# A change to a kernel

A Trainium2 kernel in Tile for eight cores. Each change is traced through the code before it is run; then its result is given, and at the end why.

## The inputs

From the reference program:

~~~python
kernel_name = 'mk_macaron_d1_jaxref_r8_fdc081'
_drawn_inputs = setup_float32
def setup_float32(seed: int=0):
    np.random.seed(seed)
    _w = jnp.asarray
    def _L0_attn_setup():
        import jax, jax.numpy as jnp
        import numpy as np
        EMBED_DIM = 128
        NUM_HEADS = 16
        HEAD_DIM = EMBED_DIM // NUM_HEADS
        MASKED = True
        key = jax.random.key(0)
        ks = jax.random.split(key, 9)
        B, S, E = (4, 256, EMBED_DIM)
        sc = 1.0 / np.sqrt(E)
        return {'x': jax.random.normal(ks[0], (B, S, E), jnp.float32), 'wq': jax.random.normal(ks[1], (E, E), jnp.float32) * sc, 'bq': jax.random.normal(ks[2], (E,), jnp.float32) * 0.02, 'wk': jax.random.normal(ks[3], (E, E), jnp.float32) * sc, 'bk': jax.random.normal(ks[4], (E,), jnp.float32) * 0.02, 'wv': jax.random.normal(ks[5], (E, E), jnp.float32) * sc, 'bv': jax.random.normal(ks[6], (E,), jnp.float32) * 0.02, 'wo': jax.random.normal(ks[7], (E, E), jnp.float32) * sc, 'bo': jax.random.normal(ks[8], (E,), jnp.float32) * 0.02}
    _L0_attn_in = _L0_attn_setup()
    def _L0_ffn_setup():
        import jax, jax.numpy as jnp
        import numpy as np
        N_EXP = 8
        TOP_K = 2
        CAPACITY_FACTOR = 1.25
        key = jax.random.key(0)
        ks = jax.random.split(key, 5)
        B, T, D = (4, 128, 128)
        H = 4 * D
        E = N_EXP
        x = jax.random.normal(ks[0], (B, T, D), jnp.float32)
        gate_w = jax.random.normal(ks[1], (D, E), jnp.float32) * 0.02
        c_fc = jax.random.normal(ks[2], (E, D, H), jnp.float32) * 0.02
        fc_bias = jnp.zeros((E, 1, H), jnp.float32)
        c_proj = jax.random.normal(ks[3], (E, H, D), jnp.float32) * 0.02
        proj_bias = jnp.zeros((E, 1, D), jnp.float32)
        return dict(x=x, gate_w=gate_w, c_fc=c_fc, fc_bias=fc_bias, c_proj=c_proj, proj_bias=proj_bias)
    _L0_ffn_in = _L0_ffn_setup()
    _d = {'L0_attn_x': _L0_attn_in['x'], 'L0_attn_wq': _L0_attn_in['wq'], 'L0_attn_bq': _L0_attn_in['bq'], 'L0_attn_wk': _L0_attn_in['wk'], 'L0_attn_bk': _L0_attn_in['bk'], 'L0_attn_wv': _L0_attn_in['wv'], 'L0_attn_bv': _L0_attn_in['bv'], 'L0_attn_wo': _L0_attn_in['wo'], 'L0_attn_bo': _L0_attn_in['bo'], 'L0_ffn_gate_w': _L0_ffn_in['gate_w'], 'L0_ffn_c_fc': _L0_ffn_in['c_fc'], 'L0_ffn_fc_bias': _L0_ffn_in['fc_bias'], 'L0_ffn_c_proj': _L0_ffn_in['c_proj'], 'L0_ffn_proj_bias': _L0_ffn_in['proj_bias']}
    _x0 = _d['L0_attn_x']
    _d['L0_attn_x'] = jax.random.normal(jax.random.fold_in(jax.random.key(0), 1), (4, 1024, 128), dtype=_x0.dtype)
    del _x0
    return _d
def setup_float32(seed=0):
    import zlib
    import numpy as np
    out = dict(_drawn_inputs(seed))
    spreads = {'L0_ffn_fc_bias': (0.0, 0.452), 'L0_ffn_proj_bias': (0.0, 0.1)}
    factors = {'L0_attn_bq': 8.0, 'L0_attn_bk': 8.0, 'L0_attn_bo': 2.694}
    for name, (base, spread) in spreads.items():
        noise = np.random.default_rng([zlib.crc32(name.encode()), seed]).standard_normal(out[name].shape)
        drawn = base * np.exp(spread * noise) if base else spread * noise
        out[name] = jnp.asarray(drawn.astype(out[name].dtype))
    for name, factor in factors.items():
        out[name] = (out[name] * factor).astype(out[name].dtype)
    return out
def setup_inputs():
    return {k: jnp.asarray(v).astype(jnp.bfloat16) for k, v in setup_float32(0).items()}
~~~

## The kernel

This version passes the check below.

~~~python
import numpy as np
import ml_dtypes
import concourse.bass as bass
import concourse.tile as tile
from concourse import mybir
from concourse.kernels.custom_comms.operand import DstId, remote_transfer
from concourse.kernels.custom_comms.subchip_allgather import plan
from concourse.libnrt import PhysicalAddress, get_dma_mask_from_physical
BF = mybir.dt.bfloat16
F32 = mybir.dt.float32
AF = mybir.ActivationFunctionType
ALU = mybir.AluOpType
AX = mybir.AxisListType
CHIP = [list(range(8))]
CAP = 1280.0
EPS = 1e-5
SCALE = float(1.0 / np.sqrt(8.0))
LIM = 40.0 * 40.0 * 8.0
def input_shard_spec():
    return {"L0_attn_x": (("core_a", "core_b"), None, None)}
def _consts():
    bf = ml_dtypes.bfloat16
    i = np.arange(128)
    c = np.arange(64)
    per = np.zeros((8, 128, 64 + 128 + 8), np.float32)
    big = float(ml_dtypes.finfo(bf).max)
    for r in range(8):
        p, b = r % 2, r // 2
        m = np.zeros((128, 64), np.float32)
        m[:64] = c[:64, None] <= c[None, :]
        m[64:] = c[:64, None] <= c[None, :] - 1 + p
        per[r, :, 0:64] = m * big
        per[r, :, 64:192] = i[:, None] < i[None, :] + p
        per[r, :, 192:200] = (np.arange(8) // 2 < b)[None, :]
    sh = np.zeros((128, 128 * 3 + 4 + 16), np.float32)
    sh[:, 0:128] = np.eye(128)
    sh[:, 128:256] = np.eye(128)
    sh[127, 128:256] -= 1.0
    sh[:, 256:384] = i[:, None] < i[None, :]
    sh[:, 384:388] = i[:, None] // 8 % 4 == np.arange(4)[None, :]
    sh[:, 388:404] = i[:, None] // 8 == np.arange(16)[None, :]
    return per.astype(bf), sh.astype(bf)
def kernel(tc, ins, outs):
    from contextlib import ExitStack
    with ExitStack() as st:
        _kernel(tc, ins, outs[0], st)
def _kernel(tc, ins, out, st):
    from contextlib import ExitStack
    nc = tc.nc
    v, s, t, g = nc.vector, nc.scalar, nc.tensor, nc.gpsimd
    P = 128
    HALF = ((0, 1), (2, 3))
    per_np, sh_np = _consts()
    per_d = nc.inline_tensor(per_np, name="percore")
    sh_d = nc.inline_tensor(sh_np, name="shconst")
    pid = nc.sync.partition_id()
    vpid = v.partition_id()
    cp = st.enter_context(tc.sbuf_pool(name="cp", bufs=1))
    GA = cp.tile([P, 8, 64], BF, name="GA")
    GB = [cp.tile([P, 8, 32], BF, name=f"GB{h}") for h in (0, 1)]
    ko = [cp.tile([P, 2, 256], BF, name=f"ko{h}") for h in (0, 1)]
    every = [cp.tile([P, 2, 8, 128], BF, name=f"every{h}") for h in (0, 1)]
    cc = st.enter_context(
        tc.collective(replica_groups=CHIP, shared_outs=[x[:] for x in (GA, *GB, *ko, *every)], sems=9))
    wk = st.enter_context(tc.sbuf_pool(name="wk", bufs=2))
    ps = st.enter_context(tc.psum_pool(name="ps", bufs=1))
    st.enter_context(tc.manual_schedule())
    turn = {"big": 0, "bank": 0, "esp": 0}
    def big(nm, n=2):
        k = turn["big"] % n
        turn["big"] = k + 1
        return ps.tile([P, 2, 512], F32, name=nm, tag=f"d{k}", offset=4096 * k)
    def single(nm, k, shape=(P, 512), dt=F32):
        return ps.tile(list(shape), dt, name=nm, tag=f"b{k}", offset=2048 * k)
    def bank(nm, k=None):
        if k is None:
            k = 4 + turn["bank"]
            turn["bank"] ^= 1
        return single(nm, k, (P, 2, 2, 128))
    def small(nm, shape=(P, 512), dt=F32, tag="small"):
        return single(nm, {"cx": 6, "small": 7}[tag], shape, dt)
    xf = [cp.tile([P, 2, 2, 128], BF, name=f"xf{h}") for h in (0, 1)]
    def load_x(h):
        nc.sync.dma_start(
            out=xf[h][:], in_=ins["L0_attn_x"][0, 512 * h : 512 * h + 512].rearrange("(j i q) d -> i j q d", j=2, i=128, q=2))
    load_x(0)
    sh = cp.tile([P, 404], BF, name="sh")
    W1r = [cp.tile([P, 2, 512], BF, name=f"w1r{k}") for k in range(4)]
    W1 = cp.tile([P, 8, 512], BF, name="w1")
    W2 = [cp.tile([P, 2, 4, 128], BF, name=f"w2_{k}") for k in range(4)]
    gw = cp.tile([P, 8], BF, name="gw")
    per = cp.tile([P, 200], BF, name="per")
    b2 = cp.tile([P, 128], BF, name="b2")
    bcol = cp.tile([P, 3], BF, name="bcol")
    bo2 = cp.tile([P, 128], BF, name="bo2")
    borow = cp.tile([1, 128], BF, name="borow")
    wraw = cp.tile([P, 4, 128], BF, name="wraw")
    def load_w1(q, k):
        q.dma_start(out=W1r[k][:], in_=ins["L0_ffn_c_fc"][2 * k : 2 * k + 2].rearrange("e d h -> d e h"))
    rb = cp.tile([P, 6, 512], BF, name="rb")
    def load_row(q, k):
        q.dma_start(
            out=rb[:, 2 * k - 2 : 2 * k, :],
            in_=ins["L0_ffn_c_fc"][2 * k : 2 * k + 2, 127:128, :].rearrange("e o h -> o e h").to_broadcast([P, 2, 512]))
    s.dma_start(out=sh[:], in_=sh_d[:, :])
    load_w1(nc.sync, 0)
    s.dma_start(out=W1[127:128, :, :], in_=ins["L0_ffn_fc_bias"][:, :, :].rearrange("e o h -> o e h"))
    load_x(1)
    s.dma_start(out=gw[:], in_=ins["L0_ffn_gate_w"][:, :])
    load_w1(nc.sync, 1)
    load_row(nc.sync, 1)
    load_w1(nc.sync, 2)
    load_row(nc.sync, 2)
    def load_w2(k):
        nc.sync.dma_start(
            out=W2[k][:], in_=ins["L0_ffn_c_proj"][2 * k : 2 * k + 2].rearrange("e (p c) d -> p e c d", c=4))
    load_w2(0)
    load_w1(nc.sync, 3)
    load_row(nc.sync, 3)
    nc.sync.dma_start(out=per[:], in_=per_d[bass.ds(pid, 1), :, :].rearrange("o p f -> (o p) f"))
    load_w2(1)
    ident, drop, tri, hmask = sh[:, 0:128], sh[:, 128:256], sh[:, 256:384], sh[:, 384:388]
    hsum = sh[:, 388:404]
    cmask, ptri, earl = per[:, 0:64], per[:, 64:192], per[:, 192:200]
    warm = cp.tile([P, 2], F32, name="warm")
    g.memset(warm[:], 0.0)
    mhalf = cp.tile([P, 2], F32, name="mhalf")
    g.memset(mhalf[:], -0.5)
    iota8 = cp.tile([P, 8], F32, name="iota8")
    g.iota(iota8[:], pattern=[[1, 8]], base=0, channel_multiplier=0, allow_small_or_imprecise_dtypes=True)
    s.activation(out=warm[:, 1:2], in_=warm[:, 0:1], func=AF.Gelu)
    gwf = cp.tile([P, 8], BF, name="gwf")
    zeros = cp.tile([P, 512], BF, name="zeros")
    v.memset(zeros[:], 0.0)
    def keep_warm(n, bk=7):
        held["idle"] = idle = single("idle", bk)
        for k in range(n):
            t.matmul(idle[:], lhsT=zeros[:, 0:128], rhs=zeros[:], start=True, stop=True)
    held = {}
    keep_warm(7, 5)
    fxT = [cp.tile([P, 256], BF, name=f"fxT{h}") for h in (0, 1)]
    for h in (0, 1):
        v.memset(fxT[h][:], 1.0)
    ones = cp.tile([P, 128], BF, name="ones")
    v.memset(ones[:], 1.0)
    wb = cp.tile([P, 4, 128], BF, name="wb")
    g.memset(wb[:], 0.0)
    g.memset(b2[:], 0.0)
    g.memset(bo2[:], 0.0)
    vA = [cp.tile([P, 4, 16, 9], BF, name=f"vA{h}") for h in (0, 1)]
    esp = [cp.tile([P, 4, 256], BF, name=f"esp{k}") for k in range(4)]
    esq = [cp.tile([P, 8, 128], BF, name=f"esq{k}") for k in (0, 1)]
    for h in (0, 1):
        v.memset(vA[h][:, :, :, 8:9], 1.0)
    for x in esp + esq:
        v.memset(x[:, :, 0:64], 0.0)
    class Norm:
        def __init__(self, src, dst, js, tag):
            self.src, self.dst, self.js, self.tag = src, dst, js, tag
        def stats(self):
            self.sums()
            self.scale()
        def sums(self):
            n = len(self.js)
            self.stt = wk.tile([P, n, 6], F32, name="bst", tag="bst" + self.tag)
            for k, j in enumerate(self.js):
                v.bn_stats(out=self.stt[:, k, :], in_=self.src(j))
        def scale(self):
            n = len(self.js)
            self.mv = wk.tile([P, n, 2], F32, name="mv", tag="mv" + self.tag)
            self.rs = wk.tile([P, n], F32, name="rs", tag="rs" + self.tag)
            for k, j in enumerate(self.js):
                v.bn_aggr(out=self.mv[:, k, :], in_=self.stt[:, k, :])
            ve = wk.tile([P, n], F32, name="ve", tag="ve" + self.tag)
            v.tensor_scalar(out=ve[:], in0=self.mv[:, :, 1], scalar1=EPS, scalar2=None, op0=ALU.add)
            g.tensor_tensor(out=self.rs[:], in0=ve[:], in1=mhalf[:, 0:n], op=ALU.pow)
        def apply(self):
            for k, j in enumerate(self.js):
                v.tensor_scalar(
                    out=self.dst[:, j, :], in0=self.src(j), scalar1=self.mv[:, k, 0:1], scalar2=self.rs[:, k : k + 1],
                    op0=ALU.subtract, op1=ALU.mult,
                )
    def transpose2(src, js, tag="small"):
        pt = small("pt", (P, 256), BF, tag)
        for k, j in enumerate(js):
            t.transpose(pt[:, 128 * k : 128 * (k + 1)], src[:, j, :], ident)
        return pt
    HALF = ((0, 1), (2, 3))
    class Ffn:
        def __init__(self, nm, src, pieces):
            self.nm, self.src, self.pieces = nm, src, pieces
            self.xn = cp.tile([P, 4, 128], BF, name=nm + "xn", tag="ffnxn")
            self.ln = [Norm(src, self.xn, HALF[h], "f") for h in (0, 1)]
            self.oh = [cp.tile([P, len(js), 16], BF, name=f"{nm}oh{k}") for k, (_, _, js) in enumerate(pieces)]
            self.base = [cp.tile([P, 24], BF, name=f"{nm}base{k}") for k in range(len(pieces))]
            self.peer = [cp.tile([P, len(js), 16], BF, name=f"{nm}peer{k}") for k, (_, _, js) in enumerate(pieces)]
            self.ohw = cp.tile([P, 4, 16], F32, name=nm + "ohw", tag="ffnohw")
            self.W = cp.tile([P, 4, 8], F32, name=nm + "W", tag="ffnW")
            self.WT = cp.tile([P, 512], BF, name=nm + "WT", tag="ffnWT")
            self.hT = [[None] * 8, [None] * 8]
            self.lg = {}
            self.op = {}
            self.inited = set()
            self.z = cp.tile([P, 8, 2, 128], BF, name=nm + "z", tag="ffnz")
            self.late = 8
            self.dg = cp.tile([P, 2, 8, 128], BF, name=nm + "dg", tag="ffndg")
        def tr(self, h, tag="small"):
            self.pt = getattr(self, "pt", {})
            self.pt[h] = transpose2(self.xn, HALF[h], tag)
        def evac(self, h):
            v.tensor_copy(out=fxT[h][0:127, :], in_=self.pt[h][0:127, :])
        def gate(self, k, js):
            n = len(self.pieces[k][2])
            if k not in self.lg:
                self.lg[k] = small("lg", (P, n, 8))
            for j in js:
                t.matmul(
                    self.lg[k][:, j - self.pieces[k][2][0], :], lhsT=fxT[j // 2][:, 128 * (j % 2) : 128 * (j % 2) + 128],
                    rhs=gwf[:], start=True, stop=True)
        def route(self, k):
            G, sem, js = self.pieces[k]
            n = len(js)
            ls = wk.tile([P, n, 8], F32, name="ls", tag=f"ls{n}")
            v.tensor_copy(out=ls[:], in_=self.lg[k][:])
            mx = wk.tile([P, n, 8], F32, name="mx", tag=f"mx{n}")
            ix = wk.tile([P, n, 8], mybir.dt.uint32, name="ix", tag=f"ix{n}")
            for a in range(n):
                v.max(out=mx[:, a, :], in_=ls[:, a, :])
            for a in range(n):
                v.max_index(out=ix[:, a, :], in_max=mx[:, a, :], in_values=ls[:, a, :])
            ixf = wk.tile([P, 2 * n], F32, name="ixf", tag=f"ixf{n}")
            v.tensor_copy(out=ixf[:].rearrange("p (a b) -> p a b", b=2), in_=ix[:, :, 0:2])
            ohv = self.oh[k][:].rearrange("p j (k e) -> p (j k) e", k=2)
            v.tensor_tensor(
                out=ohv, in0=iota8[:, None, :].to_broadcast([P, 2 * n, 8]),
                in1=ixf[:, :, None].to_broadcast([P, 2 * n, 8]), op=ALU.is_equal,
            )
            self.inc = cc.remote_dma_broadcast_einops(
                G[:], self.oh[k][:].rearrange("p j f -> p (j f)"), remote_sem=sem, repeat="R p f -> S p R f")
            d = wk.tile([P, n], F32, name="d", tag=f"d{n}")
            v.tensor_tensor(out=d[:], in0=mx[:, :, 0], in1=mx[:, :, 1], op=ALU.subtract)
            self.d = d
        def probs(self, k):
            n = len(self.pieces[k][2])
            j0 = self.pieces[k][2][0]
            th = wk.tile([P, n], F32, name="th", tag=f"th{n}")
            s.activation(out=th[:], in_=self.d[:], func=AF.Tanh, scale=0.5)
            pw = wk.tile([P, n, 2], F32, name="pw", tag=f"pw{n}")
            g.tensor_scalar(out=pw[:, :, 0], in0=th[:], scalar1=0.25, scalar2=0.25, op0=ALU.mult, op1=ALU.add)
            g.tensor_scalar(out=pw[:, :, 1], in0=th[:], scalar1=-0.25, scalar2=0.25, op0=ALU.mult, op1=ALU.add)
            g.tensor_tensor(
                out=self.ohw[:, j0 : j0 + n, :].rearrange("p j (k e) -> p (j k) e", k=2),
                in0=self.oh[k][:].rearrange("p j (k e) -> p (j k) e", k=2),
                in1=pw[:].rearrange("p j k -> p (j k)")[:, :, None].to_broadcast([P, 2 * n, 8]), op=ALU.mult)
        def counts(self, k):
            G, sem, js = self.pieces[k]
            n = len(js)
            cc.wait_inc(sem, self.inc, acquire=[G[:]])
            gs = wk.tile([P, 8, 16], BF, name="gs", tag="gs")
            gm = wk.tile([P, 8, 16], BF, name="gm", tag="gm")
            v.tensor_copy(
                out=self.peer[k][:].rearrange("p j f -> p (j f)"),
                in_=G[:].rearrange("p (b q) f -> p b q f", q=2)[:, bass.ds(vpid // 2, 1), bass.ds(1 - vpid % 2, 1), :].rearrange("p b q f -> p (b q f)"))
            with nc.allow_low_precision("counts up to 32 are exact in bf16"):
                v.tensor_reduce(out=gs[:], in_=G[:].rearrange("p r (j f) -> p r f j", j=n), axis=AX.X, op=ALU.add)
                v.tensor_tensor(out=gm[:], in0=gs[:], in1=earl[:, :, None].to_broadcast([P, 8, 16]), op=ALU.mult)
                v.tensor_reduce(out=self.base[k][:, 16:24], in_=gs[:, :, 0:8].rearrange("p r f -> p f r"), axis=AX.X, op=ALU.add)
                v.tensor_reduce(out=self.base[k][:, 0:16], in_=gm[:].rearrange("p r f -> p f r"), axis=AX.X, op=ALU.add)
        def ranks(self):
            rk = small("rk", (P, 4, 16))
            t.matmul(rk[:, :, :], lhsT=ones[:], rhs=zeros[:, 0:64].rearrange("p (j f) -> p j f", j=4), start=True, stop=False)
            for k, (G, sem, js) in enumerate(self.pieces):
                n, j0 = len(js), js[0]
                for src, tr in ((self.oh[k], tri), (self.peer[k], ptri)):
                    t.matmul(rk[:, j0 : j0 + n, :], lhsT=tr, rhs=src[:], start=False, stop=False)
                    for a, j in enumerate(js):
                        if j < 3:
                            t.matmul(
                                rk[:, j + 1 : 4, :], lhsT=ones[:], rhs=src[:, a : a + 1, :].to_broadcast([P, 3 - j, 16]),
                                start=False, stop=False)
            for k in range(len(self.pieces)):
                t.matmul(rk[:, :, 8:16], lhsT=ones[:], rhs=self.base[k][:, None, 16:24].to_broadcast([P, 4, 8]), start=False, stop=False)
                t.matmul(
                    rk[:, :, :], lhsT=ones[:], rhs=self.base[k][:, None, 0:16].to_broadcast([P, 4, 16]), start=False,
                    stop=k == len(self.pieces) - 1)
            kw = wk.tile([P, 4, 16], F32, name="kw", tag="kw")
            v.scalar_tensor_tensor(out=kw[:], in0=rk[:], scalar=CAP, in1=self.ohw[:], op0=ALU.is_lt, op1=ALU.mult)
            v.tensor_tensor(out=self.W[:], in0=kw[:, :, 0:8], in1=kw[:, :, 8:16], op=ALU.add)
            g.tensor_copy(out=wb[:, :, 0:8], in_=self.W[:])
        def bias(self):
            wt = small("wt", (P, 512), BF, "cx")
            for j in range(4):
                t.transpose(wt[:, 128 * j : 128 * j + 128], wb[:, j, :], ident)
            v.tensor_copy(out=self.WT[:], in_=wt[:])
        def bias_init(self, h, acc):
            self.inited.add(h)
            bp = small("bp", (P, 2, 128), F32, "cx")
            for k, j in enumerate(HALF[h]):
                t.matmul(bp[:, k, :], lhsT=self.WT[:, 128 * j : 128 * j + 128], rhs=b2[:], start=True, stop=True)
            for k, j in enumerate(HALF[h]):
                v.tensor_tensor(out=acc[:, j, :], in0=bp[:, k, :], in1=self.src(j), op=ALU.add)
        def up(self, h, e):
            hp = big("hp")
            hv = hp[:].rearrange("p a b -> p (a b)")
            for c in range(4):
                t.matmul(
                    hv[:, 256 * c : 256 * c + 256], lhsT=W1[:, e, :].rearrange("d (p c) -> d c p", c=4)[:, c, :],
                    rhs=fxT[h][:], start=True, stop=True,
                )
            hT = cp.tile([P, 4, 256], BF, name="hT", tag=f"hT{h}", bufs=8)
            s.activation(out=hT[:].rearrange("p c n -> p (c n)"), in_=hv, func=AF.Gelu)
            self.hT[h][e] = hT
        def down(self, h, e, bk=None):
            if e % 2 == 0 or bk is not None:
                self.bank = bank("op", bk)
            op, hT = self.bank[:, e % 2], self.hT[h][e]
            for k in (0, 1):
                for c in range(4):
                    t.matmul(
                        op[:, k, :], lhsT=hT[:, c, 128 * k : 128 * k + 128], rhs=W2[e // 2][:, e % 2, c, :],
                        start=c == 0, stop=c == 3)
            self.op[h, e] = op
        def add(self, h, e, acc, dst=None):
            op = self.op.pop((h, e))
            for k in (0, 1):
                j = HALF[h][k]
                v.scalar_tensor_tensor(
                    out=(acc if dst is None else dst)[:, j, :], in0=op[:, k, :], scalar=self.W[:, j, e : e + 1],
                    in1=acc[:, j, :], op0=ALU.mult, op1=ALU.add,
                )
        def adds(self, h, e, acc, dst=None):
            self.add(h, e, acc)
            self.add(h, e + 1, acc, dst)
        def downs(self, h, e, k=None):
            self.down(h, e, k)
            self.down(h, e + 1)
        def stash(self, e):
            v.tensor_copy(out=self.z[:, e : e + 2, :, :], in_=self.bank[:])
        def diag(self):
            m = self.late
            for eng, k, e0, n in ((g, 1, m - 4, 4), (v, 0, 0, m), (v, 1, 0, m - 4)):
                if n == 0:
                    continue
                eng.tensor_tensor(
                    out=self.dg[:, k, e0 : e0 + n, :], in0=ident[:, None, :].to_broadcast([P, n, 128]),
                    in1=self.W[:, k, e0 : e0 + n, None].to_broadcast([P, n, 128]), op=ALU.mult)
        def total(self, acc):
            tp = small("tot", (P, 2, 128))
            for k in (0, 1):
                t.matmul(tp[:, k, :], lhsT=self.WT[:, 128 * k : 128 * k + 128], rhs=b2[:], start=True, stop=False)
                for e in range(self.late):
                    t.matmul(
                        tp[:, k, :], lhsT=self.dg[:, k, e, :], rhs=self.z[:, e, k, :], start=False, stop=e == self.late - 1)
            for k in (0, 1):
                v.tensor_tensor(out=acc[:, k, :], in0=tp[:, k, :], in1=self.src(k), op=ALU.add)
    acc1 = cp.tile([P, 4, 128], F32, name="acc1")
    acc2 = cp.tile([P, 4, 128], F32, name="acc2")
    acc3 = cp.tile([P, 4, 128], F32, name="acc3")
    fin = cp.tile([P, 4, 128], BF, name="fin")
    f1 = Ffn("f1", lambda j: xf[j // 2][:, j % 2, bass.ds(vpid % 2, 1), :].rearrange("p q d -> p (q d)"), [(GA, cc.sems[0], (0, 1, 2, 3))])
    wps = {}
    def w1mm(e):
        wps[e] = bank("wp", {0: 4, 1: 2, 2: 4, 3: 3}.get(e))[:].rearrange("p a k d -> p (a k d)")
        t.matmul(wps[e], lhsT=drop, rhs=W1r[e // 2][:, e % 2, :], start=True, stop=True)
    def w1evac(e, eng):
        if eng is s:
            s.activation(out=W1[0:127, e, :], in_=wps[e][0:127, :], func=AF.Copy)
        else:
            v.tensor_copy(out=W1[0:127, e, :], in_=wps[e][0:127, :])
    def w1sub(e):
        v.tensor_tensor(out=W1[0:127, e, :], in0=W1r[e // 2][0:127, e % 2, :], in1=rb[0:127, e - 2, :], op=ALU.subtract)
    f1.late = 4
    v.memset(gwf[:], 0.0)
    f1.ln[0].stats()
    f1.ln[1].sums()
    for e in (0, 1):
        w1mm(e)
        w1evac(e, s)
    gp = small("gp", (P, 8), tag="cx")
    t.matmul(gp[:], lhsT=drop, rhs=gw[:], start=True, stop=True)
    f1.ln[0].apply()
    f1.ln[1].scale()
    f1.tr(0)
    f1.evac(0)
    v.tensor_copy(out=gwf[0:127, :], in_=gp[0:127, :])
    v.tensor_copy(out=warm[:, 0:1], in_=held["idle"][:, 0:1])
    w1sub(2)
    w1sub(3)
    f1.ln[1].apply()
    f1.up(0, 0)
    f1.up(0, 1)
    f1.tr(1, "cx")
    f1.evac(1)
    f1.gate(0, (0, 1, 2, 3))
    w1sub(4)
    f1.route(0)
    v.memset(W2[2][0:1, 0, 0, 0:1], 0.0)
    load_w2(2)
    load_w2(3)
    for k, nm in enumerate(("wq", "wk", "wv", "wo")):
        nc.sync.dma_start(out=wraw[:, k, :], in_=ins["L0_attn_" + nm][:, :])
    nc.sync.dma_start(out=b2[0:8, :], in_=ins["L0_ffn_proj_bias"][:, :, :].rearrange("e o d -> (e o) d"))
    for k, nm in enumerate(("bq", "bk", "bv")):
        nc.sync.dma_start(out=bcol[:, k : k + 1], in_=ins["L0_attn_" + nm][:].rearrange("(p o) -> p o", o=1))
    nc.sync.dma_start(out=borow[:], in_=ins["L0_attn_bo"][:].rearrange("(o d) -> o d", o=1))
    f1.up(0, 2)
    w1sub(5)
    f1.probs(0)
    f1.down(0, 0)
    f1.up(0, 3)
    w1sub(6)
    w1sub(7)
    f1.down(0, 1)
    f1.stash(0)
    f1.up(0, 4)
    f1.down(0, 2)
    f1.up(0, 5)
    f1.counts(0)
    f1.down(0, 3)
    f1.up(0, 6)
    f1.ranks()
    f1.stash(2)
    f1.down(0, 4)
    f1.up(0, 7)
    f1.diag()
    f1.bias()
    f1.down(0, 5)
    f1.up(1, 0)
    f1.total(acc1)
    f1.adds(0, 4, acc1)
    f1.down(0, 6)
    f1.up(1, 1)
    f1.down(0, 7)
    f1.adds(0, 6, acc1)
    f1.up(1, 2)
    hm = cp.tile([P, 4, 64], BF, name="hm")
    g.tensor_copy(out=hm[:], in_=hmask[:, :, None].to_broadcast([P, 4, 64]))
    WT = cp.tile([P, 4, 128], BF, name="WT")
    pw_ = small("pw", (P, 512), BF)
    for k in range(4):
        t.transpose(pw_[:, 128 * k : 128 * k + 128], wraw[:, k, :], ident)
    v.tensor_copy(out=WT[:].rearrange("p k d -> p (k d)"), in_=pw_[:])
    xn2 = cp.tile([P, 4, 128], BF, name="xn2")
    kT = [cp.tile([P, 4, 2, 64], BF, name=f"kT{h}") for h in (0, 1)]
    qs = [cp.tile([P, 256], BF, name=f"qs{h}") for h in (0, 1)]
    qm = [cp.tile([P, 4, 256], BF, name=f"qm{h}") for h in (0, 1)]
    kx = [cp.tile([P, 4, 2, 64], BF, name=f"kx{h}") for h in (0, 1)]
    ln2 = [Norm(lambda j: acc1[:, j, :], xn2, HALF[h], "a") for h in (0, 1)]
    def a_tr(h):
        held["pt"] = transpose2(xn2, HALF[h], ("cx", "small")[h])
    def a_own(h):
        v.tensor_copy(out=ko[h][:, 0, :], in_=held["pt"][:])
        for arm in tc.SwitchCoreId([mybir.EngineType.Pool], n=128):
            me = plan(2, 0)[arm.pa.phys]
            (w,) = [w for w in me.writes if w.dst != me.phys]
            pa = PhysicalAddress.from_phys(w.dst)
            mask = get_dma_mask_from_physical(me.phys, w.dst)
            cc.remote_dma(
                ko[h][:, 1, :], ko[h][:, 0, :], remote_sem=cc.sems[3 + h], pid=pa.pnc, routing_id=pa.rid, dma_engine_mask=mask)
        g.tensor_copy(out=kx[h][:, :, 0, :], in_=ko[h][:, 0, :].rearrange("p (t c) -> p t c", t=4))
    def k_evac(h, q, src, eng):
        dst = kT[h][:, :, q, :]
        src = src.rearrange("p (t c) -> p t c", t=4)
        if eng is s:
            s.activation(out=dst, in_=src, func=AF.Identity, bias=bk32[:])
        else:
            v.tensor_scalar(out=dst, in0=src, scalar1=bcol[:, 1:2], scalar2=None, op0=ALU.add)
    def a_q(h, eng):
        qk = small("qk", (P, 2, 256))
        t.matmul(qk[:, 0, :], lhsT=WT[:, 0, :], rhs=ko[h][:, 0, :], start=True, stop=True)
        t.matmul(qk[:, 1, :], lhsT=WT[:, 1, :], rhs=ko[h][:, 0, :], start=True, stop=True)
        v.tensor_scalar(out=qs[h][:], in0=qk[:, 0, :], scalar1=bcol[:, 0:1], scalar2=None, op0=ALU.add)
        k_evac(h, 0, qk[:, 1, :], eng)
    def a_qm(h):
        for c in (0, 2):
            v.tensor_tensor(
                out=qm[h][:, c : c + 2, :].rearrange("p m (t c) -> p m t c", t=4),
                in0=qs[h][:, None, :].to_broadcast([P, 2, 256]).rearrange("p m (t c) -> p m t c", t=4),
                in1=hm[:, c : c + 2, None, :].to_broadcast([P, 2, 4, 64]), op=ALU.mult)
    def a_peer(h, eng):
        cc.wait_inc(cc.sems[3 + h], 16, acquire=[ko[h][:, 1, :]])
        kp = single("kp", 5, (P, 256))
        t.matmul(kp[:], lhsT=WT[:, 1, :], rhs=ko[h][:, 1, :], start=True, stop=True)
        v.tensor_copy(out=kx[h][:, :, 1, :], in_=ko[h][:, 1, :].rearrange("p (t c) -> p t c", t=4))
        k_evac(h, 1, kp[:], eng)
    def b_q():
        qk = small("qk", (P, 256))
        t.matmul(qk[:], lhsT=WT[:, 0, :], rhs=ko[1][:, 0, :], start=True, stop=True)
        v.tensor_scalar(out=qs[1][:], in0=qk[:], scalar1=bcol[:, 0:1], scalar2=None, op0=ALU.add)
    def b_k():
        cc.wait_inc(cc.sems[4], 16, acquire=[ko[1][:, 1, :]])
        kp = small("kp", (P, 2, 256))
        t.matmul(kp[:].rearrange("p q c -> p (q c)"), lhsT=WT[:, 1, :], rhs=ko[1][:].rearrange("p q c -> p (q c)"), start=True, stop=True)
        v.tensor_copy(out=kx[1][:, :, 1, :], in_=ko[1][:, 1, :].rearrange("p (t c) -> p t c", t=4))
        v.tensor_scalar(
            out=kT[1][:].rearrange("p t q c -> p q t c"), in0=kp[:].rearrange("p q (t c) -> p q t c", t=4),
            scalar1=bcol[:, 1:2], scalar2=None, op0=ALU.add)
    def a_v(h):
        vp = small("vp", (P, 4, 128))
        for b in range(4):
            t.matmul(vp[:, b, :], lhsT=kx[h][:, b, :, :].rearrange("p q c -> p (q c)"), rhs=WT[:, 2, :], start=True, stop=True)
        v.tensor_copy(
            out=vA[h][:, :, :, 0:8].rearrange("p b h d -> p (b h) d"), in_=vp[:].rearrange("p b (h d) -> p (b h) d", h=16))
    def groups(h):
        out = []
        for tb in range(4 * h + 4):
            c0 = max(0, 64 * (tb - 4 * h))
            nx = 2 if c0 < 128 else 4
            out += [(tb, c0, x, nx) for x in range(0, 4, nx)]
        return out
    LAG = 3
    def attend(bg, idle):
        gr = [(h, *x) for h in (0, 1) for x in groups(h)]
        evs = []
        turn["big"] = 0
        last = len(gr) - 1
        due = {p: [p - LAG] for p in range(LAG, last)}
        due[LAG], due[LAG + 1], due[LAG + 2], due[LAG + 3] = [], [0, 1], [], [2, 3]
        due[last] = [last - 3, last - 2]
        due[last + 1], due[last + 2] = [last - 1], [last]
        for p in range(len(gr) + 2):
            if p <= last:
                h, tb, c0, x0, nx = gr[p]
                n = 256 - c0
                sps = [big("sp", 3) for _ in (0, 1)]
                for _ in range(idle.get(p, 2)):
                    t.matmul(sps[0][:, 0, :], lhsT=zeros[:, 0:128], rhs=zeros[:], start=True, stop=True)
                for r in range(4):
                    rows = slice(32 * r, 32 * r + 32)
                    t.matmul(
                        sps[r // 2][:, r % 2, 0 : nx * n].rearrange("p (x c) -> p x c", x=nx),
                        lhsT=kT[tb // 4][rows, tb % 4, :, :].rearrange("p q c -> p (q c)"),
                        rhs=qm[h][rows, x0 : x0 + nx, c0:256], start=True, stop=True)
                for a in (0, 1):
                    if n == 192:
                        ev, pad = esp[turn["esp"] % 4][:], 64
                        turn["esp"] += 1
                    elif n == 64:
                        ev, pad = esq[a][:], 64
                    else:
                        es = wk.tile([P, 1024], BF, name="es", tag="es", bufs=8)
                        ev, pad = es[:].rearrange("p (h c) -> p h c", c=n), 0
                    s.activation(
                        out=ev[:, :, pad : pad + n].rearrange("p (a x) c -> p a x c", a=2),
                        in_=sps[a][:, :, 0 : nx * n].rearrange("p a (x c) -> p a x c", x=nx), func=AF.Exp, scale=SCALE)
                    evs.append((ev, pad))
            todo = bg.get(p, [])
            own = [o for o in due.get(p, ()) if o not in todo]
            for o in own:
                mask(*gr[o], evs[2 * o : 2 * o + 2])
            for f in [*todo, *own]:
                if callable(f):
                    f()
                else:
                    if f not in own:
                        mask(*gr[f], evs[2 * f : 2 * f + 2])
                    weigh(*gr[f], evs[2 * f : 2 * f + 2])
    def mask(h, tb, c0, x0, nx, evs):
        if tb // 4 == h:
            for ev, pad in evs:
                v.tensor_tensor(
                    out=ev[:, :, pad : pad + 64], in0=ev[:, :, pad : pad + 64],
                    in1=cmask[:, None, :].to_broadcast([P, 2 * nx, 64]), op=ALU.min)
    def weigh(h, tb, c0, x0, nx, evs):
        if tb == 0 and x0 == 0:
            cx = small("cx", (P, 2, 16, 9), tag="cx")
            held["cx"] = cx
            t.matmul(cx[:].rearrange("p a h d -> p (a h d)"), lhsT=ones[:], rhs=zeros[:, 0:288], start=True, stop=False)
        cx = held["cx"]
        for a in (0, 1):
            ev, pad = evs[a]
            for k in range(2 * nx):
                hd = 4 * (2 * a + k // nx) + x0 + k % nx
                for qt in range(c0 // 128, 2):
                    lo = 128 * qt - c0 + pad
                    t.matmul(
                        cx[:, qt, hd, :], lhsT=ev[:, k, lo : lo + 128], rhs=vA[tb // 4][:, tb % 4, hd, :],
                        start=False, stop=False)
        if tb == 4 * h + 3:
            t.matmul(
                cx[:].rearrange("p a h d -> p (a h d)"), lhsT=ones[:], rhs=zeros[:, 0:288], start=False, stop=True)
            p_norm(h)
    def normed(cx, cn):
        cv = cx[:].rearrange("p a h d -> p (a h) d")
        ri = wk.tile([P, 32], F32, name="ri", tag="ri")
        v.reciprocal(out=ri[:], in_=cv[:, :, 8])
        v.tensor_tensor(
            out=cn[:].rearrange("p a (h d) -> p (a h) d", h=16), in0=cv[:, :, 0:8], in1=ri[:, :, None].to_broadcast([P, 32, 8]), op=ALU.mult)
    def p_norm(h):
        held["cn"] = wk.tile([P, 2, 128], BF, name="cn", tag="cn")
        normed(held["cx"], held["cn"])
    n2 = cp.tile([16, 2, 2], F32, name="n2")
    okh = [cp.tile([16, 1], BF, name=f"okh{h}") for h in (0, 1)]
    flag = cp.tile([1, 2], mybir.dt.int32, name="flag")
    unsafe = {}
    sq = [cp.tile([P, 3, 256], BF, name=f"sq{h}") for h in (0, 1)]
    def b_sqq(h):
        g.tensor_tensor(out=sq[h][:, 0, :], in0=qs[h][:], in1=qs[h][:], op=ALU.mult)
    def b_sqk(h):
        kv = kT[h][:].rearrange("p t q c -> p (t q c)")
        g.tensor_tensor(out=sq[h][:, 1:3, :].rearrange("p a c -> p (a c)"), in0=kv, in1=kv, op=ALU.mult)
    def b_norm(h, a):
        pn = small("pn", (16, 512 if a else 256))
        t.matmul(pn[:], lhsT=hsum, rhs=sq[h][:, a : 2 * a + 1, :].rearrange("p a c -> p (a c)"), start=True, stop=True)
        v.tensor_reduce(out=n2[:, h, a : a + 1], in_=pn[:], axis=AX.X, op=ALU.max)
    def b_ok(h):
        kn = n2[:, 0, 1:2]
        if h == 1:
            kn = wk.tile([16, 1], F32, name="kn", tag="kn")[:]
            g.tensor_tensor(out=kn, in0=n2[:, 0, 1:2], in1=n2[:, 1, 1:2], op=ALU.add)
        pr = wk.tile([16, 1], F32, name="pr", tag="pr")
        g.tensor_tensor(out=pr[:], in0=n2[:, h, 0:1], in1=kn, op=ALU.mult)
        g.tensor_scalar(out=okh[h][:], in0=pr[:], scalar1=LIM, scalar2=None, op0=ALU.is_le)
    def b_flag(h):
        pf = small("pf", (1, 1))
        t.matmul(pf[:], lhsT=ones[0:16, 0:1], rhs=okh[h][:], start=True, stop=True)
        v.tensor_scalar(out=flag[0:1, h : h + 1], in0=pf[:], scalar1=15.5, scalar2=None, op0=ALU.is_lt)
    def b_load(h):
        unsafe[h] = nc.values_load(flag[0:1, h : h + 1], min_val=0, max_val=1)
    def exact(h, table):
        cn = held["cn"]
        with tc.If(unsafe[h] != 0):
            lm = wk.tile([P, 2, 128], BF, name="lm", tag="lm", bufs=1)
            v.memset(lm[:], 0.0)
            v.memset(lm[:, 1, 0:64], -1e30)
            for b in (0, 1):
                v.tensor_scalar(
                    out=lm[:, b, 64 * b : 64 * b + 64], in0=cmask, scalar1=1.0, scalar2=-1e30, op0=ALU.is_lt, op1=ALU.mult)
            ctx = wk.tile([P, 2, 16, 9], F32, name="fctx", tag="fctx", bufs=1)
            with tc.For_i(0, 16, 1) as hd:
                qh = wk.tile([P, 256], BF, name="fqh", tag="fqh", bufs=1)
                vh = wk.tile([P, 8, 9], BF, name="fvh", tag="fvh", bufs=1)
                cl = wk.tile([P, 1], F32, name="fcl", tag="fcl", bufs=1)
                v.tensor_copy(out=cl[:], in_=hsum[:, bass.ds(hd, 1)])
                v.tensor_scalar(out=qh[:], in0=qs[h][:], scalar1=cl[:], scalar2=None, op0=ALU.mult)
                for k in range(h + 1):
                    v.tensor_copy(
                        out=vh[:, 4 * k : 4 * k + 4, :], in_=vA[k][:, :, bass.ds(hd, 1), :].rearrange("p b o d -> p b (o d)"))
                for qt in (0, 1):
                    nb = 4 * h + 2 * qt + 2
                    sv = big("fsp", 1)[:].rearrange("p a b -> p (a b)")
                    for kb in range(0, nb, 4):
                        m = min(4, nb - kb)
                        t.matmul(
                            sv[:, 128 * kb : 128 * (kb + m)], lhsT=qh[:, 128 * qt : 128 * qt + 128],
                            rhs=kT[kb // 4][:, 0:m, :, :].rearrange("p t q c -> p (t q c)"), start=True, stop=kb + 4 < nb)
                    for b in (0, 1):
                        kb = nb - 2 + b
                        t.matmul(sv[:, 128 * kb : 128 * kb + 128], lhsT=lm[:, b, :], rhs=ident, start=False, stop=b == 1)
                    mx = wk.tile([P, 2], F32, name="fmx", tag="fmx")
                    v.tensor_reduce(out=mx[:, 0:1], in_=sv[:, 0 : 128 * nb], axis=AX.X, op=ALU.max)
                    v.tensor_scalar(out=mx[:, 1:2], in0=mx[:, 0:1], scalar1=-SCALE, scalar2=None, op0=ALU.mult)
                    pe = wk.tile([P, 1024], BF, name="fpe", tag="fpe", bufs=1)
                    s.activation(out=pe[:, 0 : 128 * nb], in_=sv[:, 0 : 128 * nb], func=AF.Exp, scale=SCALE, bias=mx[:, 1:2])
                    pt = single("fpt", 4, (P, 1024), BF)
                    for kb in range(nb):
                        t.transpose(pt[:, 128 * kb : 128 * kb + 128], pe[:, 128 * kb : 128 * kb + 128], ident)
                    pT = wk.tile([P, 1024], BF, name="fpT", tag="fpT", bufs=1)
                    v.tensor_copy(out=pT[:, 0 : 128 * nb], in_=pt[:, 0 : 128 * nb])
                    cx = small("fcx", (P, 9))
                    for kb in range(nb):
                        t.matmul(cx[:], lhsT=pT[:, 128 * kb : 128 * kb + 128], rhs=vh[:, kb, :], start=kb == 0, stop=kb == nb - 1)
                    v.tensor_copy(out=ctx[:, qt, bass.ds(hd, 1), :].rearrange("p o d -> p (o d)"), in_=cx[:])
            normed(ctx, cn)
            if table is not None:
                s.activation(out=warm[:, 1:2], in_=warm[:, 0:1], func=table)
    def p_tr(h):
        pt = transpose2(held["cn"], (0, 1))
        cT = wk.tile([P, 256], BF, name="cT", tag="cT")
        v.tensor_copy(out=cT[:], in_=pt[:])
        held["cT"] = cT
    def p_out(h):
        xp = small("xp", (P, 2, 128))
        for k in (0, 1):
            t.matmul(xp[:, k, :], lhsT=held["cT"][:, 128 * k : 128 * k + 128], rhs=WT[:, 3, :], start=True, stop=False)
            t.matmul(xp[:, k, :], lhsT=ones[:], rhs=bo2[:], start=False, stop=True)
        v.tensor_tensor(out=acc2[:, 2 * h : 2 * h + 2, :], in0=xp[:], in1=acc1[:, 2 * h : 2 * h + 2, :], op=ALU.add)
    bk32 = cp.tile([P, 1], F32, name="bk32")
    g.tensor_copy(out=bk32[:], in_=bcol[:, 1:2])
    ln2[0].stats()
    f1.up(1, 3)
    f1.bias_init(1, acc1)
    f1.up(1, 4)
    f1.down(1, 0, 4)
    ln2[0].apply()
    f1.up(1, 5)
    f1.down(1, 1)
    f1.up(1, 6)
    a_tr(0)
    a_own(0)
    f1.add(1, 0, acc1)
    f1.up(1, 7)
    a_q(0, s)
    a_qm(0)
    f1.downs(1, 2, 6)
    a_peer(0, v)
    s.activation(out=warm[:, 1:2], in_=warm[:, 0:1], func=AF.Exp)
    f1.add(1, 1, acc1)
    f2 = Ffn("f2", lambda j: acc2[:, j, :], [(GB[h], cc.sems[1 + h], HALF[h]) for h in (0, 1)])
    def obias():
        pb = small("pbo", (P, 128))
        t.matmul(pb[0:1, :], lhsT=bcol[:, 2:3], rhs=WT[:, 3, :], start=True, stop=True)
        v.tensor_tensor(out=bo2[0:1, :], in0=pb[0:1, :], in1=borow[:], op=ALU.add)
    attend({
        0: [lambda: f1.downs(1, 4, 7), lambda: f1.adds(1, 2, acc1)],
        1: [lambda: f1.downs(1, 6, 6), lambda: f1.adds(1, 4, acc1),
            lambda: f1.adds(1, 6, acc1), lambda: ln2[1].stats()],
        2: [lambda: a_v(0)],
        3: [lambda: keep_warm(4, 6), lambda: b_sqq(0), lambda: b_sqk(0), lambda: ln2[1].apply()],
        4: [lambda: a_tr(1), lambda: a_own(1), lambda: keep_warm(2), 0, b_q, lambda: a_qm(1)],
        5: [lambda: keep_warm(3), lambda: b_sqq(1)],
        6: [lambda: b_norm(0, 0)],
        7: [lambda: b_norm(0, 1), lambda: b_ok(0)],
        8: [lambda: b_flag(0), b_k, lambda: b_sqk(1)],
        9: [lambda: a_v(1), lambda: b_load(0)],
        10: [lambda: exact(0, None), lambda: p_tr(0), obias],
        11: [lambda: p_out(0), lambda: f2.ln[0].stats()],
        12: [lambda: f2.ln[0].apply()],
        13: [lambda: f2.tr(0), lambda: f2.evac(0)],
        14: [lambda: f2.gate(0, HALF[0]), lambda: f2.route(0), lambda: b_norm(1, 0)],
        15: [lambda: f2.probs(0), lambda: b_norm(1, 1), lambda: b_ok(1)],
        17: [lambda: b_flag(1)],
        18: [lambda: f2.counts(0), lambda: b_load(1)],
        20: [lambda: turn.update(big=1), lambda: f2.up(0, 0)],
    }, {0: 0, 1: 0, 2: 0, 3: 0, 4: 0, 5: 0, 6: 0})
    f2.up(0, 1)
    exact(1, AF.Gelu)
    p_tr(1)
    f2.up(0, 2)
    p_out(1)
    f2.ln[1].stats()
    f2.down(0, 0)
    f2.up(0, 3)
    f2.down(0, 1)
    f2.stash(0)
    f2.up(0, 4)
    f2.down(0, 2)
    f2.up(0, 5)
    f2.ln[1].apply()
    f2.tr(1)
    f2.evac(1)
    f2.down(0, 3)
    f2.gate(1, HALF[1])
    f2.route(1)
    f2.stash(2)
    f2.up(0, 6)
    f2.probs(1)
    f2.down(0, 4)
    f2.up(0, 7)
    f2.down(0, 5)
    f2.counts(1)
    f2.stash(4)
    f2.up(1, 0)
    f2.down(0, 6)
    f2.up(1, 1)
    f2.down(0, 7)
    f2.up(1, 2)
    f2.stash(6)
    f2.ranks()
    f2.down(1, 0)
    f2.up(1, 3)
    f2.diag()
    f2.bias()
    f2.down(1, 1)
    f2.up(1, 4)
    f2.down(1, 2)
    f2.bias_init(1, acc3)
    f2.adds(1, 0, acc3)
    f2.up(1, 5)
    f2.total(fin)
    f2.down(1, 3)
    ov = out.rearrange("b (j i q) d -> j i b (q d)", j=4, i=128, q=2)
    def store(h):
        inc = []
        for k, j in enumerate(HALF[h]):
            inc.append(cc.remote_dma_broadcast_einops(
                every[h][:, k, :, :], fin[:, j, :], remote_sem=cc.sems[5 + j], repeat="R p d -> S p R d"))
        for k, j in enumerate(HALF[h]):
            cc.wait_inc(cc.sems[5 + j], inc[k], acquire=[every[h][:, k, :, :]])
            nc.sync.dma_start(out=ov[j], in_=every[h][:, k, :, :].rearrange("p (b q) d -> p b (q d)", q=2))
    store(0)
    f2.adds(1, 2, acc3)
    f2.up(1, 6)
    f2.down(1, 4, 4)
    f2.add(1, 4, acc3)
    f2.up(1, 7)
    for e in (5, 6, 7):
        f2.down(1, e, e)
        f2.add(1, e, acc3, fin if e == 7 else None)
    store(1)
~~~

## The check

Each version is built for the chip and then run in the instruction-level simulator with its race detector on. The run must end, and the outputs must be finite and agree with the reference within bounds. A version can fail by a data race, a semaphore race, a deadlock, NaN or inf, wrong values, a read of memory that it has not written, or a refusal by the build. The simulator fills memory that was never written with NaN and refuses most reads of bytes that still belong to an earlier tile. Tile gives a tile its slot at its first write; tiles of one tag take their slots in the order in which the code first writes them, while other ready work may be reordered; a deadlock over slots is found when the kernel is built.

## Change 1, to the kernel above

~~~diff
--- before.py
+++ after.py
@@ -203,6 +203,7 @@
             self.inited = set()
             self.z = cp.tile([P, 8, 2, 128], BF, name=nm + "z", tag="ffnz")
             self.late = 8
+            self.pr = {}
             self.dg = cp.tile([P, 2, 8, 128], BF, name=nm + "dg", tag="ffndg")
         def tr(self, h, tag="small"):
             self.pt = getattr(self, "pt", {})
@@ -310,6 +311,19 @@
             hT = cp.tile([P, 4, 256], BF, name="hT", tag=f"hT{h}", bufs=8)
             s.activation(out=hT[:].rearrange("p c n -> p (c n)"), in_=hv, func=AF.Gelu)
             self.hT[h][e] = hT
+        def pre(self, e, k):
+            if k == 0:
+                self.pr[e] = cp.tile([P, 4, 256], BF, name="pre", tag="pre", bufs=5)
+            pp = small("pp", (P, 2, 256))
+            for c in (0, 1):
+                t.matmul(
+                    pp[:, c, :], lhsT=W1[:, e, :].rearrange("d (p c) -> d c p", c=4)[:, 2 * k + c, :], rhs=fxT[0][:],
+                    start=True, stop=True)
+            v.tensor_copy(out=self.pr[e][:, 2 * k : 2 * k + 2, :], in_=pp[:])
+        def act(self, e):
+            hT = cp.tile([P, 4, 256], BF, name="hT", tag="hT0", bufs=8)
+            s.activation(out=hT[:], in_=self.pr.pop(e)[:], func=AF.Gelu)
+            self.hT[0][e] = hT
         def down(self, h, e, bk=None):
             if e % 2 == 0 or bk is not None:
                 self.bank = bank("op", bk)
@@ -546,13 +560,14 @@
                     evs.append((ev, pad))
             todo = bg.get(p, [])
             own = [o for o in due.get(p, ()) if o not in todo]
-            for o in own:
+            early = own if p < 7 else due.get(p, ())
+            for o in early:
                 mask(*gr[o], evs[2 * o : 2 * o + 2])
             for f in [*todo, *own]:
                 if callable(f):
                     f()
                 else:
-                    if f not in own:
+                    if f not in early:
                         mask(*gr[f], evs[2 * f : 2 * f + 2])
                     weigh(*gr[f], evs[2 * f : 2 * f + 2])
     def mask(h, tb, c0, x0, nx, evs):
@@ -714,48 +729,50 @@
         8: [lambda: b_flag(0), b_k, lambda: b_sqk(1)],
         9: [lambda: a_v(1), lambda: b_load(0)],
         10: [lambda: exact(0, None), lambda: p_tr(0), obias],
-        11: [lambda: p_out(0), lambda: f2.ln[0].stats()],
-        12: [lambda: f2.ln[0].apply()],
+        11: [lambda: p_out(0), lambda: f2.ln[0].stats(), lambda: b_norm(1, 0)],
+        12: [lambda: f2.ln[0].apply(), lambda: b_norm(1, 1), lambda: b_ok(1)],
         13: [lambda: f2.tr(0), lambda: f2.evac(0)],
-        14: [lambda: f2.gate(0, HALF[0]), lambda: f2.route(0), lambda: b_norm(1, 0)],
-        15: [lambda: f2.probs(0), lambda: b_norm(1, 1), lambda: b_ok(1)],
-        17: [lambda: b_flag(1)],
-        18: [lambda: f2.counts(0), lambda: b_load(1)],
-        20: [lambda: turn.update(big=1), lambda: f2.up(0, 0)],
-    }, {0: 0, 1: 0, 2: 0, 3: 0, 4: 0, 5: 0, 6: 0})
-    f2.up(0, 1)
+        14: [lambda: f2.gate(0, HALF[0]), lambda: f2.route(0), 11, lambda: f2.pre(0, 0)],
+        15: [lambda: f2.pre(0, 1), 12, lambda: f2.pre(1, 0), lambda: f2.probs(0)],
+        16: [lambda: f2.pre(1, 1), 13, lambda: f2.pre(2, 0)],
+        17: [lambda: f2.pre(2, 1), 14, lambda: b_flag(1)],
+        18: [lambda: f2.pre(3, 0), 15, lambda: f2.pre(3, 1)],
+        19: [lambda: f2.pre(4, 0), 16, lambda: b_load(1), lambda: f2.counts(0), lambda: f2.pre(4, 1)],
+        20: [lambda: turn.update(big=1), lambda: f2.up(0, 5)],
+    }, {0: 0, 1: 0, 2: 0, 3: 0, 4: 0, 5: 0, 6: 0, 15: 0, 16: 0, 17: 0, 18: 0, 19: 0})
+    f2.act(0)
     exact(1, AF.Gelu)
     p_tr(1)
-    f2.up(0, 2)
+    f2.act(1)
     p_out(1)
     f2.ln[1].stats()
+    f2.up(0, 6)
+    f2.act(4)
+    f2.up(0, 7)
     f2.down(0, 0)
-    f2.up(0, 3)
     f2.down(0, 1)
     f2.stash(0)
-    f2.up(0, 4)
-    f2.down(0, 2)
-    f2.up(0, 5)
     f2.ln[1].apply()
+    f2.act(2)
     f2.tr(1)
     f2.evac(1)
-    f2.down(0, 3)
     f2.gate(1, HALF[1])
     f2.route(1)
-    f2.stash(2)
-    f2.up(0, 6)
+    f2.act(3)
     f2.probs(1)
     f2.down(0, 4)
-    f2.up(0, 7)
     f2.down(0, 5)
+    f2.up(1, 0)
+    f2.stash(4)
+    f2.down(0, 6)
+    f2.down(0, 7)
+    f2.up(1, 1)
     f2.counts(1)
-    f2.stash(4)
-    f2.up(1, 0)
-    f2.down(0, 6)
-    f2.up(1, 1)
-    f2.down(0, 7)
+    f2.down(0, 2)
+    f2.stash(6)
     f2.up(1, 2)
-    f2.stash(6)
+    f2.down(0, 3)
+    f2.stash(2)
     f2.ranks()
     f2.down(1, 0)
     f2.up(1, 3)
~~~

### Trace

1. The diff, hunk by hunk.
- `Ffn.__init__`: `self.pr = {}`, a Python dict.
- New `pre(e, k)`: tag `pre`, 5 slots of [P,4,256] BF; PSUM bank 7 tile `pp`; reads `W1` and `fxT[0]`. New `act(e)`: reads `pr[e]`, writes a `hT0` slot.
- `attend`: `early` decides which groups are masked before the `todo` list.
- Background dict: `b_norm(1,*)` and `b_ok(1)` go to 11 and 12; `pre` calls fill 14 to 19; group numbers 11 to 16 become explicit; `b_load(1)` and `counts(0)` go to 19; `up(0,5)` is at 20; the idle dict gains zeros for 15 to 19.
- Tail: `act` replaces `up(0,0..4)`; the `down`/`stash` calls are reordered (banks 4 and 5, `z`); `counts(1)` moves.

2. `pre` for e = 0, first trips. `pre(0,0)` allocates the tile, runs two matmuls of 256 columns into `pp` (2*256*4 = 2048 bytes, one bank), and copies to `pr[0][:, 0:2, :]`. `pre(0,1)` takes c = 2, 3 and fills 2:4. The middle and last trips, e = 2 and e = 4, are the same. Each half is a closed start/stop pair: the second matmul's `start=True` clears bits over the bank but not data, as the Trainium skill's PSUM page states, and neither matmul accumulates onto the first. Five e values fit five slots, so no slot waits. The operands are legal: VectorE reads PSUM and writes SBUF.

3. Is `fxT[0]` the f2 version when `pre(0,0)` runs? `f2.evac(0)` is at 13 and `pre(0,0)` at 14. It stays valid: the next `fxT` write is `f2.evac(1)`, which writes `fxT[1]`. Closed.

4. Bank 7 among its neighbours. At 14, `gate` writes `lg` and `route(0)` copies it with `v.tensor_copy(out=ls[:], in_=self.lg[k][:])` before `pre` allocates `pp`. At 17, `pf` is read into `flag` right after its matmul. Each tile of tag `b7` that is read at all is drained before the next is allocated. `cx` is in bank 6, so the open accumulation there is not in this bank. Closed.

5. Group order. `groups(0)` gives 2+2+1+1 = 6 and `groups(1)` gives 6*2+2 = 14, so `len(gr)` = 20 and `last` = 19. `due[14]` = [11] through `due[18]` = [15]; `due[19]` = [16, 17]; 20 gives [18] and 21 gives [19]. At 14, `todo` holds 11, so `own` = [] and `early` = [11]: it is masked once, and `if f not in early` skips the second mask. At 19, `early` = [16, 17]: 16 is weighed inside `todo`, 17 after it. At 4 (p < 7) `early` = `own` = [1], and 0 is masked in the loop as before. No group is lost or doubled. Closed.

6. Moved norms. `b_norm(1,0)` at 11 needs `sq[1][:,0]` from `b_sqq(1)` at 5; `b_norm(1,1)` at 12 needs `b_sqk(1)` at 8; `b_ok(1)` follows, and `b_flag(1)` at 17 precedes `b_load(1)` at 19. `counts(0)` at 19 still follows `route(0)` at 14, which set `self.inc`; `route(1)` overwrites it only later. `probs(0)` uses `self.d` before `route(1)` replaces it. Closed.

7. Gelu inputs. `act(e)` pops `pr[e]` for e = 0, 1, 4, 2, 3, all complete by 19. The hT0 allocation order becomes 5, 0, 1, 6, 4, 7, 2, 3: eight allocations, eight slots. The f1 tiles of that tag were last read by f1's half-0 `down` calls, long before. Each `hT[0][e]` precedes its down: `act(0)`, `act(1)` before `down(0,0)` and `down(0,1)`; 4 and 5 before `down(0,4)` and `down(0,5)`; `act(2)`, `act(3)` before `down(0,2)` and `down(0,3)`. Space grows by 5*2048 = 10 KiB; the large tiles (hT 32 KiB, es 16 KiB, W1, W1r, W2 8 KiB each, every 8 KiB, esp 8 KiB and smaller ones) add up to about 168 KiB, under about 208 KiB.

8. `up` slots. At 20 `turn.update(big=1)` makes `up(0,5)` take d1, banks 2 and 3. `exact(1)` takes `big("fsp",1)`, d0, and leaves `turn["big"]` at 1. The following ups alternate between d1 and d0, with banks 4 and 5 left to `bank`. Closed.

9. The `stash` calls depend on hidden state: `self.bank` is replaced by `down` when `if e % 2 == 0 or bk is not None`, and `stash(e)` copies `self.bank[:]`, whatever it is at that call, into `z[:, e:e+2]`. Does each stash still follow its own pair? The new order:
- `down(0,0)`, `down(0,1)`, `stash(0)`: matching pair.
- `down(0,4)`, `down(0,5)`, `up(1,0)`, `stash(4)`: matching pair.
- `down(0,6)`, `down(0,7)`, `up(1,1)`, `counts(1)`, `down(0,2)`, `stash(6)`.
- `up(1,2)`, `down(0,3)`, `stash(2)`.

10. The third line fails that test. `down(0,2)` has e % 2 == 0, so `self.bank` becomes a new tile before `stash(6)` runs. `turn["bank"]` alternates: f1's four unnumbered pairs end it at 0 (its later downs pass explicit banks), so f2 takes 4 for 0/1, 5 for 4/5, 4 for 6/7 and 5 for 2/3. `stash(6)` therefore reads the 2/3 tile in bank 5, not the 6/7 tile in bank 4.

11. What of that tile is written then? `down(0,2)` writes `self.bank[:, 0]`: [P,2,128] F32, bytes 0 to 1023 of the bank. `self.bank[:, 1]`, bytes 1024 to 2047, is written only by `down(0,3)`, which the code places after `stash(6)` and `up(1,2)`. Could reordering put it first? The kernel is under `tc.manual_schedule()`, and a read recorded before that write only makes the write wait for it. So the copy `in_=self.bank[:]` reads a half that its tile never wrote; the bytes are still those of `down(0,5)` from the 4/5 tile. The simulator refuses such a read.

12. Consequences if the read were allowed: `z[6]` would hold expert 2's product and `z[7]` expert 5's, and `total(fin)` would weigh them with `dg` of experts 6 and 7. The true 6/7 bank is read by nobody. `stash(2)` itself is sound, since `down(0,3)` reuses the same tile. So the values are wrong too, but only after the refused read.

13. Remaining tail: `counts(1)` precedes `ranks`, and `ranks`, `diag` and `bias` precede `total(fin)`. The later `down(1,0)` takes bank 4, with no wait that lacks a writer. No deadlock appears.

14. Weighing: `stash(6)` after `down(0,2)` is certain on every schedule and comes before the wrong output could be compared. The forecast is a refused read of bytes that still belong to an earlier tile, with wrong values as the second-ranked effect.

Verdict before the run: it reads memory that it has not written, or goes out of bounds (chance of passing: 3 in 100).

### Result

The version read memory that it had not written, or went out of bounds.

~~~text
concourse.bass_interp.WorkerFailure: Worker process crashed during simulation: 1 (exit code 1), 2 (exit code 1), 4 (exit code 1), 6 (exit code 1), 7 (exit code 1), 8 (exit code 1)
Worker 1 raised RuntimeError: Attempt to read data for psum tensor op_2040 (id: 135) accessed memory that's potentially conflicting with
- op_1983 (line 74, id: 131)
(The other workers' errors are in this exception's `raised`, and on stderr.)
~~~

## Trying a fix

Steps 10 and 11 already found this fault: op_2040 (id 135) is the 2/3 tile that `stash(6)` reads, and op_1983 (id 131) is likely the 4/5 tile. `stash(6)` must precede `down(0, 2)`; every other stash follows its own pair.

~~~diff
--- before.py
+++ after.py
@@ -769,6 +769,6 @@
     f2.up(1, 1)
     f2.counts(1)
+    f2.stash(6)
     f2.down(0, 2)
-    f2.stash(6)
     f2.up(1, 2)
     f2.down(0, 3)
~~~

`stash(6)` now reads the 6/7 tile in bank 4, both halves written, and `down(0, 2)` then opens the 2/3 tile in bank 5, which `stash(4)` has left. `stash(2)` still follows `down(0, 3)`, and `down(1, 0)` takes bank 4 after its copy. No tile or byte is added. The remaining risk is a fault that the crash hid, in the new `pre` tiles rounded to bf16 before Gelu or in the moved `counts`; nothing in the code points to one. Chance of passing: 92 in 100.

The patched version passed the check.

The check passed, which fits the cause; the patched version was not run on a chip. The patch cures the fault: `stash(6)` copies the finished 6/7 tile before `self.bank` is replaced. It keeps all of change 1 except the place of that one copy. Having `stash` take its pair's tile as an argument would also mend it. `pre`, `act`, `early` and the moved norms passed together, so none is proven alone.

## Why change 1 failed

The rule comes from the check: the simulator refuses most reads of bytes that still belong to an earlier tile, this VectorE copy among them. Before the change, only `up(1, 2)` stood between `down(0, 7)` and `stash(6)`, and `up` leaves `self.bank` alone.

A chip would be harmed (not run): by the code, `z[6]` gets expert 2's product and `z[7]` expert 5's, and `total(fin)` weighs both as experts 6 and 7.

The trace in hindsight. The forecast was right, by the right cause. Steps 9 to 11 decided it, and they hold. Recounted: 20 groups, the `due` entries, 2048 bytes for `pp`, eight `hT0` allocations, the bank parity and the 1024-byte half all agree. Step 11's "only makes the write wait for it" rests on builder behaviour that the printed code does not show; the message agrees with it. Step 12's second effect, wrong `z[6]` and `z[7]`, has the same cause, and the patched version has it no longer. That version keeps `pre`, `act`, `early` and the moved norms, so its pass settles those doubts for the simulator only.

To carry over. When calls that share a mutable handle such as `self.bank` are reordered, list which call last set it before each reader, and check that every byte that the reader takes from that tile is written before the read.
